# A change to a kernel

A Trainium2 kernel in Tile for eight cores. Each change is traced through the code before it is run; then its result is given, and at the end why.

## The inputs

From the reference program:

~~~python
kernel_name = 'mk_adaln_d2_jaxref_r4_e0c72a'
~~~

The reference program's inputs, by name, type and shape, before any split over the cores:

~~~text
L0_attn_x: bfloat16 [2, 2048, 256]
L0_attn_W_kv_down: bfloat16 [256, 128]
L0_attn_W_k_up: bfloat16 [128, 256]
L0_attn_W_v_up: bfloat16 [128, 256]
L0_attn_W_q: bfloat16 [256, 256]
L0_attn_W_q_rope: bfloat16 [256, 32]
L0_attn_W_k_rope: bfloat16 [128, 32]
L0_attn_W_o: bfloat16 [256, 256]
L0_ffn_gate_w: bfloat16 [256, 8]
L0_ffn_gate_b: bfloat16 [8]
L0_ffn_w1: bfloat16 [8, 256, 256]
L0_ffn_b1: bfloat16 [8, 256]
L0_ffn_w2: bfloat16 [8, 256, 256]
L0_ffn_b2: bfloat16 [8, 256]
L0_ffn_w3: bfloat16 [8, 256, 256]
L0_ffn_b3: bfloat16 [8, 256]
L0_c: bfloat16 [2, 256]
L0_wmod: bfloat16 [256, 1536]
L1_attn_W_A: bfloat16 [16, 256]
L1_attn_W_V: bfloat16 [256, 256]
L1_attn_W_O: bfloat16 [256, 256]
L1_attn_b_O: bfloat16 [256]
L1_ffn_W_r: bfloat16 [256, 256]
L1_ffn_W_k: bfloat16 [256, 256]
L1_ffn_W_v: bfloat16 [256, 256]
L1_ffn_mu_r: bfloat16 [256]
L1_ffn_mu_k: bfloat16 [256]
L1_c: bfloat16 [2, 256]
L1_wmod: bfloat16 [256, 1536]
~~~

## The kernel

This version passes the check below.

~~~python
from contextlib import ExitStack
import ml_dtypes
import numpy as np
from concourse import mybir
import concourse.bass as bass
BF = mybir.dt.bfloat16
F16 = mybir.dt.float16
F32 = mybir.dt.float32
F32R = mybir.dt.float32r
A = mybir.ActivationFunctionType
ALU = mybir.AluOpType
AX = mybir.AxisListType
G8 = [list(range(8))]
SHIFT = 16.0
ISQ = float(1.0 / np.sqrt(48.0))
EPS = 1e-5
KR = 64
NSEM = 32
NB = 8
def input_shard_spec():
    heads = (None, ("core_b", "hbm"))
    return {
        "L0_attn_x": ("core_a", None, None),
        "L0_c": ("core_a", None),
        "L1_c": ("core_a", None),
        "L0_attn_W_q": heads,
        "L0_attn_W_k_up": heads,
        "L0_attn_W_v_up": heads,
    }
def _rope_tables():
    inv = (np.float32(1.0) / np.power(np.float32(10000.0), np.arange(0, 32, 2, dtype=np.float32) / np.float32(32))).astype(np.float32)
    fr = np.outer(np.arange(2048, dtype=np.float32), inv).astype(np.float32)
    c, s = np.cos(fr).astype(np.float32), np.sin(fr).astype(np.float32)
    cc = np.concatenate([c, c], -1).reshape(16, 128, 32).transpose(1, 0, 2)
    ss = np.concatenate([-s, s], -1).reshape(16, 128, 32).transpose(1, 0, 2)
    return np.ascontiguousarray(np.stack([cc, ss], 1)).astype(np.float32)
def kernel(tc, ins, outs):
    with ExitStack() as es:
        _body(es, tc, tc.nc, ins, outs[0])
def _body(es, tc, nc, ins, out):
    ins = {k: v[tuple(slice(None) for _ in v.shape)] for k, v in ins.items()}
    V = nc.vector
    shp = es.enter_context(tc.sbuf_pool(name="shared", bufs=1))
    def sh(name, shape, dt=F32):
        return shp.tile(shape, dt, name=name)
    osend = [sh(f"osend{c}", [128, 8, 128], F16) for c in range(2)] * 2
    orv = sh("orv", [128, 4, 8, 128], F16)
    zs, zall = sh("zs", [8, 3]), sh("zall", [8, 8, 3])
    vs, vall = sh("vs", [128, 16]), sh("vall", [128, 8, 16])
    wl = [sh(f"wl{i}", [128, 8, 2, 256], BF) for i in range(3)]
    ze = sh("ze", [16, 512], BF)
    zst, zstall = sh("zst", [16, 2]), sh("zstall", [16, 8, 2])
    bds, bdr = sh("bds", [128, 8], BF), sh("bdr", [128, 8, 8], BF)
    ys = [sh(f"ys{c}", [128, 256], BF) for c in range(4)]
    fs, fall = sh("fs", [8, 1]), sh("fall", [8, 8, 1])
    redo = sh("redo", [1, 1], mybir.dt.int32)
    shared = [orv, zall, vall, zstall, bdr, fall] + wl
    cc = es.enter_context(tc.collective(replica_groups=G8, shared_outs=[t[:] for t in shared], sems=NSEM))
    es.enter_context(tc.manual_schedule())
    semi = [0]
    def a2a(dst, src):
        s = cc.sems[semi[0]]
        semi[0] += 1
        i = cc.remote_dma_broadcast_einops(dst, src, remote_sem=s, rearrange="R p S f -> S p R f")
        cc.wait_inc(s, i, acquire=[dst])
    def ag(dst, src, block=False):
        s = cc.sems[semi[0]]
        semi[0] += 1
        i = cc.remote_dma_broadcast_einops(dst, src, remote_sem=s, repeat="R p f -> S p R f")
        cc.wait_inc(s, i, acquire=[dst], block_collective=block)
    pid = nc.partition_id()
    tabs = {}
    def table(name, data):
        if name not in tabs:
            h = nc.inline_tensor(data, name=name)
            tabs[name] = h[tuple(slice(None) for _ in data.shape)]
        return tabs[name]
    X = dict(osend=osend, orv=orv, zs=zs, zall=zall, vs=vs, vall=vall, wl=wl, ze=ze, zst=zst, zstall=zstall, bds=bds, bdr=bdr, ys=ys, a2a=a2a, ag=ag, pid=pid, table=table, redo=redo)
    with ExitStack() as e1:
        _pass(e1, tc, nc, ins, out, X, False)
    flag = nc.values_load(redo[0:1, 0:1], min_val=0, max_val=1 << 20)
    with tc.If(flag > 0):
        V.memset(orv[0:8, 0, 0, 0:1], 0.0)
        for t in (wl[0], ys[0], ys[1], ys[2], ys[3]):
            V.memset(t[0:8].rearrange("p e k o -> p (e k o)")[:, 0:1] if t is wl[0] else t[0:8, 0:1], 0.0)
        V.tensor_copy(fs[:], orv[0:8, 0, 0, 0:1])
        ag(fall[:], fs[:], block=True)
        with ExitStack() as e2:
            _pass(e2, tc, nc, ins, out, X, True)
def _pass(es, tc, nc, ins, out, X, safe):
    V, S_, P_, T_ = nc.vector, nc.scalar, nc.gpsimd, nc.tensor
    osend, orv, zs, zall, vs, vall, wl, ze, zst, zstall, bds, bdr, ys, a2a, ag, pid, table = (X[k] for k in "osend orv zs zall vs vall wl ze zst zstall bds bdr ys a2a ag pid table".split())
    cp = es.enter_context(tc.sbuf_pool(name="const", bufs=1))
    up_ = es.enter_context(tc.sbuf_pool(name="upool", bufs=4))
    w1p = es.enter_context(tc.sbuf_pool(name="work1", bufs=1))
    wp = es.enter_context(tc.sbuf_pool(name="work", bufs=2))
    ees = es.enter_context(ExitStack())
    ep = ees.enter_context(tc.sbuf_pool(name="early", bufs=1))
    ewm = ees.enter_context(tc.sbuf_pool(name="ewm", bufs=1))
    ew1p = ees.enter_context(tc.sbuf_pool(name="ew1", bufs=1))
    ewp = ees.enter_context(tc.sbuf_pool(name="ework", bufs=2))
    pp = ees.enter_context(tc.sbuf_pool(name="pexp", bufs=4))
    zdp = es.enter_context(tc.tile_pool(name="zdram", bufs=1, space=bass.MemoryType.DRAM))
    ps = es.enter_context(tc.psum_pool(name="ps_s", bufs=2))
    po = es.enter_context(tc.psum_pool(name="ps_o", bufs=1))
    pw = es.enter_context(tc.psum_pool(name="ps_w", bufs=3))
    def ct(name, shape, dt=F32):
        return cp.tile(shape, dt, name=name)
    def et(name, shape, dt=F32):
        return ep.tile(shape, dt, name=name)
    def lt(name, shape, dt=F32):
        return lp_.tile(shape, dt, name=name)
    def wt(name, shape, dt=F32):
        return wp.tile(shape, dt, name=name, tag=name)
    def ew1(name, shape, dt=F32):
        return ew1p.tile(shape, dt, name=name, tag=name)
    def ewt(name, shape, dt=F32):
        return ewp.tile(shape, dt, name=name, tag=name)
    def pwt(shape, dt=F32):
        return pw.tile(shape, dt, name="w", tag="w")
    def pst(shape, dt=F32):
        return ps.tile(shape, dt, name="S", tag="S")
    mm = T_.matmul
    orecv = [orv[:, c] for c in range(4)]
    wl1f = wl[1][:].rearrange("p e k o -> p (e k o)")
    wl0f = wl[0][:].rearrange("p e k o -> p (e k o)")
    v1r = wl1f[:, 0:2048].rearrange("p (r f) -> p r f", r=8)
    cvr = wl1f[:, 2048:4096].rearrange("p (r f) -> p r f", r=8)
    zeall = wl[2][0:16].rearrange("p e k o -> p e (k o)")
    y2 = orv[:].rearrange("p c r f -> p (c r f)").bitcast(BF).rearrange("p (c r f) -> p c r f", c=2, r=8)
    yr = [wl0f[:, 2048 * c:2048 * c + 2048].rearrange("p (r f) -> p r f", r=8) for c in range(2)] + [y2[:, c] for c in range(2)]
    M = {}
    nc.scalar.preload_act_table_set("natural_log_exp_and_others")
    b4 = (pid // 4) * 4
    rr = pid % 4
    def ident(name, dt):
        h = table(name + "_tab", np.eye(128, dtype=np.float32 if dt == F32 else ml_dtypes.bfloat16))
        t = ct(name, [128, 128], dt)
        nc.scalar.dma_start(out=t[:], in_=h)
        return t
    c_sb = ct("c_sb", [4, 128], BF)
    nc.sync.dma_start(out=c_sb[0:2, :], in_=ins["L0_c"][0].rearrange("(k p) -> k p", k=2))
    nc.sync.dma_start(out=c_sb[2:4, :], in_=ins["L1_c"][0].rearrange("(k p) -> k p", k=2))
    idb = ident("idb", BF)
    xx = et("xx", [128, 16, 256], BF)
    xv = ins["L0_attn_x"][0].rearrange("(t p) d -> p t d", p=128)
    nc.sync.dma_start(out=xx[:, 0:4, :], in_=xv[:, 0:4, :])
    wm0 = ewm.tile([128, 2, 1536], BF, name="wm0", tag="wm")
    w0r = ins["L0_wmod"].rearrange("(k p) n -> p k n", k=2)
    nc.sync.dma_start(out=wm0[:, :, 0:512], in_=w0r[:, :, 0:512])
    wkd = et("wkd", [128, 2, 128], BF)
    nc.scalar.dma_start(out=wkd[:], in_=ins["L0_attn_W_kv_down"].rearrange("(k p) n -> p k n", k=2))
    up = et("up", [128, 160], BF)
    nc.scalar.dma_start(out=up[:, 0:64], in_=ins["L0_attn_W_k_up"])
    nc.scalar.dma_start(out=up[:, 64:96], in_=ins["L0_attn_W_k_rope"])
    nc.scalar.dma_start(out=up[:, 96:160], in_=ins["L0_attn_W_v_up"])
    wq = et("wq", [128, 2, 96], BF)
    nc.sync.dma_start(out=wq[:, :, 0:64], in_=ins["L0_attn_W_q"].rearrange("(k p) n -> p k n", k=2))
    nc.sync.dma_start(out=wq[:, :, 64:96], in_=ins["L0_attn_W_q_rope"].rearrange("(k p) n -> p k n", k=2))
    idf = ident("idf", F32)
    cmask = ct("cmask", [128, 128], BF)
    cm = np.where(np.arange(128)[None, :] >= np.arange(128)[:, None], 0.0, -1e30).astype(ml_dtypes.bfloat16)
    nc.sync.dma_start(out=cmask[:], in_=table("cm_tab", cm))
    rope = et("rope", [128, 2, 16, 32])
    rtab = table("rope_tab", _rope_tables())
    nc.sync.dma_start(out=rope[:, :, 0:4], in_=rtab[:, :, 0:4])
    nc.sync.dma_start(out=xx[:, 4:8, :], in_=xv[:, 4:8, :])
    nc.sync.dma_start(out=rope[:, :, 4:16], in_=rtab[:, :, 4:16])
    nc.sync.dma_start(out=xx[:, 8:12, :], in_=xv[:, 8:12, :])
    nc.sync.dma_start(out=wm0[:, :, 512:1536], in_=w0r[:, :, 512:1536])
    nc.sync.dma_start(out=xx[:, 12:16, :], in_=xv[:, 12:16, :])
    xo = ct("xo", [128, 4, 256], BF)
    nc.sync.dma_start(out=xo[:], in_=ins["L0_attn_x"][0].rearrange("(c r p) d -> p r c d", c=4, r=4)[:, bass.ds(rr, 1), :, :].rearrange("p r c d -> p (r c) d"))
    wo = ct("wo", [128, 4, 256], BF)
    V.memset(wo[:], 0.0)
    wor = ins["L0_attn_W_o"].rearrange("(g h d) n -> h d g n", g=4, h=4)
    for h in range(4):
        nc.sync.dma_start(out=wo[32 * h:32 * h + 16, :, :], in_=wor[h])
    gwb = et("gwb", [128, 2, 8], BF)
    nc.sync.dma_start(out=gwb[:], in_=ins["L0_ffn_gate_w"].rearrange("(k p) e -> p k e", k=2))
    gbb = ct("gbb", [8, 1], BF)
    nc.sync.dma_start(out=gbb[:], in_=ins["L0_ffn_gate_b"].unsqueeze(1))
    brow = et("brow", [48, 128], BF)
    for i in range(3):
        nc.sync.dma_start(out=brow[16 * i:16 * i + 16, :], in_=ins[f"L0_ffn_b{i + 1}"].rearrange("e (k p) -> (e k) p", k=2))
    for i in range(3):
        w = wl[i]
        for k in range(2):
            nc.sync.dma_start(out=w[:, :, k, :], in_=ins[f"L0_ffn_w{i + 1}"].rearrange("e (k p) o -> k p e o", k=2)[k])
    b3r = ct("b3r", [128, 2048], BF)
    nc.sync.dma_start(out=b3r[:], in_=ins["L0_ffn_b3"].rearrange("e o -> (e o)").partition_broadcast(128))
    raw = {}
    for n in ("L1_attn_W_V", "L1_attn_W_O", "L1_ffn_W_r", "L1_ffn_W_k", "L1_ffn_W_v"):
        raw[n] = et("raw_" + n, [128, 2, 256], BF)
        nc.sync.dma_start(out=raw[n][:], in_=ins[n].rearrange("(f p) n -> p f n", f=2))
    wa_raw = et("wa_raw", [16, 256], BF)
    nc.sync.dma_start(out=wa_raw[:], in_=ins["L1_attn_W_A"])
    mu_raw = et("mu_raw", [4, 128], BF)
    nc.sync.dma_start(out=mu_raw[0:2, :], in_=ins["L1_ffn_mu_r"].rearrange("(k p) -> k p", k=2))
    nc.sync.dma_start(out=mu_raw[2:4, :], in_=ins["L1_ffn_mu_k"].rearrange("(k p) -> k p", k=2))
    bor = et("bor", [128, 256], BF)
    nc.sync.dma_start(out=bor[:], in_=ins["L1_attn_b_O"].partition_broadcast(128))
    sel = ct("sel", [16, 4])
    seltab = np.zeros((8, 16, 4), np.float32)
    for i in range(8):
        for hq in range(4):
            seltab[i, 4 * (i % 4) + hq, hq] = 1.0
    nc.sync.dma_start(out=sel[:], in_=table("sel_tab", seltab.reshape(128, 4))[bass.ds(pid * 16, 16)])
    epsT = ct("epsT", [128, 1])
    V.memset(epsT[:], EPS)
    onesb = ct("onesb", [128, 128], BF)
    V.memset(onesb[:], 1.0)
    omean = ct("omean", [128, 128])
    V.memset(omean[:], 1.0 / 256.0)
    qkp = [et(f"qkp{i}", [128, 4, 2, 2, 128], F32R) for i in range(1)]
    vaug = et("vaug", [128, 16, 4, 32], F16)
    for i in range(1):
        for o in (0, 112):
            P_.memset(qkp[i][:, :, :, :, o:o + 16].bitcast(F32), 0.0)
            P_.memset(qkp[i][:, :, 1, :, o:o + 1].bitcast(F32), 1.0)
            P_.memset(qkp[i][:, :, 0, :, o:o + 1].bitcast(F32), -SHIFT * float(np.sqrt(48.0)))
    P_.memset(vaug[:, 0:4, :, 16:32], 1.0)
    P_.memset(vaug[:, 4:16, :, 16:32], 1.0)
    for c in range(2):
        P_.memset(osend[c][:], 0.0)
    QTc = {}
    KT = [et(f"KT{i}", [128, 2048], F32R) for i in range(2)]
    def rstd_of(o, var, tmp):
        S_.activation(tmp, var, A.Ln, bias=epsT[0:var.shape[0], :])
        S_.activation(o, tmp, A.Exp, scale=-0.5)
    pt = pwt([128, 4], BF)
    T_.transpose(pt[:], c_sb[:], idb[0:4, 0:4])
    cT = ct("cT", [128, 4])
    V.tensor_copy(cT[:], pt[:])
    ce = ct("ce", [128, 4])
    S_.activation(ce[:], cT[:], A.Exp, scale=-1.0)
    V.tensor_scalar(ce[:], ce[:], 1.0, None, ALU.add)
    V.reciprocal(ce[:], ce[:])
    sc_ = ct("sc_", [128, 4])
    V.tensor_tensor(sc_[:], cT[:], ce[:], ALU.mult)
    shl = ct("shl", [128, 2, 4], BF)
    V.tensor_copy(shl[:, 0, :], sc_[:])
    V.tensor_tensor(shl[:, 1, :], sc_[:], shl[:, 0, :], ALU.subtract)
    shb = et("shb", [128, 2, 4, 128], BF)
    P_.tensor_copy(shb[:], shl[:].unsqueeze(3).to_broadcast([128, 2, 4, 128]))
    def modcols(name, wm, layer, blocks):
        p = pwt([128, 16])
        for j in blocks:
            n = 0
            for k in range(2):
                for hl in range(2):
                    mm(p[:, j:j + 1], wm[:, k, 128 * j:128 * j + 128], shl[:, hl, 2 * layer + k:2 * layer + k + 1], start=(n == 0), stop=(n == 3))
                    n += 1
        t = ct(name, [128, 12])
        for j0, j1 in ((0, 4), (6, 12)):
            n = [j for j in blocks if j0 <= j < j1]
            if n:
                V.tensor_copy(t[:, n[0]:n[-1] + 1], p[:, n[0]:n[-1] + 1])
        return t
    def modrow(name, wm, layer, idx, mul=1.0):
        p = pwt([128, 256])
        n = 0
        for k in range(2):
            for hl in range(2):
                mm(p[:], shb[:, hl, 2 * layer + k, :], wm[:, k, 256 * idx:256 * idx + 256], start=(n == 0), stop=(n == 3))
                n += 1
        t = ct(name, [128, 256])
        clampg(t[:], p[:], [128, 256], mul)
        return t
    def clampg(o, g, shape, mul=1.0):
        sg, ab = ew1("cg_s", [128, 256]), ew1("cg_a", [128, 256])
        sg, ab = sg[:, :shape[1]], ab[:, :shape[1]]
        V.tensor_scalar(sg, g, 0.0, 2.0 * mul, ALU.is_ge, ALU.mult)
        V.tensor_scalar(ab, g, -1.0, 0.25, ALU.mult, ALU.max)
        V.tensor_tensor(ab, g, ab, ALU.max)
        V.scalar_tensor_tensor(o, sg, -1.0 * mul, ab, ALU.add, ALU.mult)
    ptd = pwt([128, 2, 128], BF)
    for k in range(2):
        T_.transpose(ptd[:, k, :], wkd[:, k, :], idb[:])
    wdT = et("wdT", [128, 2, 128], BF)
    S_.copy(wdT[:], ptd[:])
    wfc = w1p.tile([128, 2, 2, 256], F32, name="wfc", tag="u0")
    wf = wfc[:, 0]
    V.tensor_copy(wf[:, :, 0:96], wq[:])
    pk = pwt([128, 2, 160])
    for k in range(2):
        mm(pk[:, k, :], wdT[:, k, :], up[:], start=True, stop=True)
    S_.copy(wf[:, :, 96:256], pk[:])
    def prelude(c):
        D = {}
        ts = slice(4 * c, 4 * c + 4)
        pad = qkp[0]
        evs = [S_.copy, V.tensor_copy] if c == 0 else [V.tensor_copy] * 2
        def stats(h):
            if h == 0:
                D["st"], D["mv"] = wt("st", [128, 4, 6]), wt("mv", [128, 4, 2])
            for t in (2 * h, 2 * h + 1):
                V.bn_stats(D["st"][:, t, :], xx[:, 4 * c + t, :])
            for t in (2 * h, 2 * h + 1):
                V.bn_aggr(D["mv"][:, t, :], D["st"][:, t, :])
            if h == 1:
                tmp, D["rstd"] = wt("lnt", [128, 4]), wt("rstd", [128, 4])
                rstd_of(D["rstd"][:], D["mv"][:, :, 1], tmp[:])
        def xtr():
            pxt = pwt([128, 2, 512], BF)
            for t in range(4):
                for k in range(2):
                    T_.transpose(pxt[:, k, 128 * t:128 * t + 128], xx[:, 4 * c + t, 128 * k:128 * k + 128], idb[:])
            D["xT"] = ewt("xT", [128, 2, 512], BF)
            evs[0](D["xT"][:], pxt[:])
        def proj(t):
            if t == 0:
                D["qkv"] = ewt("qkv", [128, 4, 256])
            p = pwt([128, 256])
            n = 0
            for hl in range(2):
                for k in range(2):
                    mm(p[:], D["xT"][:, k, 128 * t:128 * t + 128], whl[:, hl, k, :], start=(n == 0), stop=(n == 3))
                    n += 1
            V.scalar_tensor_tensor(D["qkv"][:, t, :], p[:], D["rstd"][:, t:t + 1], c0[:], ALU.mult, ALU.add)
        def place(eng, qs):
            qkv = D["qkv"]
            nq, q_0 = len(qs), min(qs)
            qk = qkv[:, :, 0:192].rearrange("p t (q f) -> p t q f", q=2)[:, :, q_0:q_0 + nq]
            t1, t2 = ew1(f"t1{q_0}", [128, 4, nq, 32]), ew1(f"t2{q_0}", [128, 4, nq, 32])
            rb = [rope[:, i, ts, :].unsqueeze(2).to_broadcast([128, 4, nq, 32]) for i in range(2)]
            eng.tensor_tensor(t1[:], qk[:, :, :, 64:96], rb[0], ALU.mult)
            eng.tensor_tensor(t2[:, :, :, 0:16], qk[:, :, :, 80:96], rb[1][:, :, :, 0:16], ALU.mult)
            eng.tensor_tensor(t2[:, :, :, 16:32], qk[:, :, :, 64:80], rb[1][:, :, :, 16:32], ALU.mult)
            for q in qs:
                qi = q - q_0
                src = qkv[:, :, 96 * q:96 * q + 64].rearrange("p t (a h d) -> p t a h d", a=2, h=2)
                for a in range(2):
                    eng.tensor_tensor(pad[:, :, q, a, 32:96].rearrange("p t (h d) -> p t h d", h=2), t1[:, :, qi, :].unsqueeze(2).to_broadcast([128, 4, 2, 32]), t2[:, :, qi, :].unsqueeze(2).to_broadcast([128, 4, 2, 32]), ALU.add)
                for h in range(2):
                    eng.tensor_copy(pad[:, :, q, :, 16 + 80 * h:32 + 80 * h], src[:, :, :, h])
        def vput():
            P_.tensor_copy(vaug[:, ts, :, 0:16], D["qkv"][:, :, 192:256].rearrange("p t (h d) -> p t h d", h=4))
        def tr(q, pr):
            if q == 0 and pr == 0:
                QTc[c] = [ewt(f"QT{i}", [128, 512], F32R) for i in range(2)]
            p = pwt([128, 4, 128])
            for t in range(4):
                mm(p[:, t, :], pad[:, t, q, pr, :], idr[:], start=True, stop=True)
            dst = KT[pr][:, 512 * c:512 * c + 512] if q else QTc[c][pr][:]
            evs[(pr + q) % 2](dst, p[:].rearrange("p a b -> p (a b)"))
        def rowmax():
            for t in range(4):
                T = 4 * c + t
                for pr in range(2):
                    for h in range(2):
                        nks = T // 4 + 1
                        mxs = ew1("mxs", [128, 8])
                        for kc in range(nks):
                            w = min(512, 128 * (T + 1) - 512 * kc)
                            p = pwt([128, 512])
                            last = kc == nks - 1
                            mm(p[:, 0:w], QTc[c][pr][64 * h:64 * h + KR, 128 * t:128 * t + 128], KT[pr][64 * h:64 * h + KR, 512 * kc:512 * kc + w], start=True, stop=not last)
                            if last:
                                mm(p[:, w - 128:w], cmask[:], idb[:], start=False, stop=True)
                            V.tensor_reduce(mxs[:, kc:kc + 1], p[:, 0:w], AX.X, ALU.max)
                        mx = ew1("mx", [128, 1])
                        V.tensor_reduce(mx[:], mxs[:, 0:nks], AX.X, ALU.max)
                        o = 112 * h
                        V.tensor_scalar(pad[:, t, 0, pr, o:o + 1], mx[:], -1.0, -SHIFT * float(np.sqrt(48.0)), ALU.mult, ALU.add)
            for pr in range(2):
                tr(0, pr)
            for o in (0, 112):
                V.memset(pad[:, :, 0, :, o:o + 1].bitcast(F32), -SHIFT * float(np.sqrt(48.0)))
        if c == 0:
            def rest():
                place(P_, [1])
                place(V, [0])
            def rest2():
                for pr in range(2):
                    for q in (0, 1):
                        tr(q, pr)
                vput()
                if safe:
                    rowmax()
            M["pl0"] = rest, rest2
            return [lambda: stats(0), lambda: stats(1), xtr] + [lambda t=t: proj(t) for t in range(4)] + [rest]
        return [lambda: stats(0), lambda: stats(1), xtr] + [lambda t=t: proj(t) for t in range(4)] + [lambda: (place(P_, [1]), place(V, [0]), vput()), lambda: None, lambda: None, lambda: tr(1, 0), lambda: tr(1, 1), lambda: tr(0, 0), lambda: (tr(0, 1), rowmax() if safe else None)]
    pl0 = prelude(0)
    for f in pl0[:3]:
        f()
    m0a = modcols("m0a", wm0, 0, [0, 1, 2, 3])
    ca1 = ct("ca1", [128, 2])
    V.tensor_scalar(ca1[:], m0a[:, 2:4], 1.0, None, ALU.add)
    idr = ct("idr", [128, 128], F32R)
    wc = wfc[:, 1]
    for k in range(2):
        V.tensor_scalar(wc[:, k, :], wf[:, k, :], ca1[:, k:k + 1], None, ALU.mult)
    pm = pwt([128, 256])
    for k in range(2):
        mm(pm[:], omean[:], wc[:, k, :], start=(k == 0), stop=(k == 1))
    sab = et("sab", [128, 2, 128])
    P_.tensor_copy(sab[:], m0a[:, 0:2].unsqueeze(2).to_broadcast([128, 2, 128]))
    pc = pwt([128, 256])
    for k in range(2):
        mm(pc[:], sab[:, k, :], wf[:, k, :], start=(k == 0), stop=(k == 1))
    c0 = et("c0", [128, 256])
    S_.copy(c0[:], pc[:])
    V.tensor_tensor(wc[:], wc[:], pm[:].unsqueeze(1).to_broadcast([128, 2, 256]), ALU.subtract)
    whl = et("whl", [128, 2, 2, 256], BF)
    V.tensor_copy(whl[:, 0], wc[:])
    V.tensor_tensor(whl[:, 1], wc[:], whl[:, 0], ALU.subtract)
    V.tensor_copy(idr[:], idf[:])
    x1 = ct("x1", [128, 4, 256])
    h2T = ct("h2T", [128, 2, 512], BF)
    lgT = ct("lgT", [8, 512])
    def layernorm_stats(xin, tag):
        st, mv = wt("st1" + tag, [128, 6]), wt("mv1" + tag, [128, 2])
        tmp, rstd = wt("lnt1" + tag, [128, 1]), wt("rstd1" + tag, [128, 1])
        V.bn_stats(st[:], xin)
        V.bn_aggr(mv[:], st[:])
        rstd_of(rstd[:], mv[:, 1:2], tmp[:])
        return mv, rstd
    def post(c):
        D = {}
        def a0():
            D["p"] = p = pwt([128, 256])
            for R in range(2):
                mm(p[:], orecv[c][:, bass.ds(b4 + R, 1), :].rearrange("p o t -> p (o t)"), wo[:, R, :], start=(R == 0), stop=False)
        def a():
            p = D["p"]
            for R in range(2, 4):
                mm(p[:], orecv[c][:, bass.ds(b4 + R, 1), :].rearrange("p o t -> p (o t)"), wo[:, R, :], start=False, stop=(R == 3))
            t = wt("xt", [128, 256])
            V.tensor_tensor(t[:], p[:], M["ga0"][:], ALU.mult)
            V.tensor_tensor(x1[:, c, :], t[:], xo[:, c, :], ALU.add)
            D["mv"], D["rstd"] = layernorm_stats(x1[:, c, :], "")
        def b():
            D["hn"] = wt("hn", [128, 256])
            V.tensor_scalar(D["hn"][:], x1[:, c, :], D["mv"][:, 0:1], D["rstd"][:], ALU.subtract, ALU.mult)
        def d():
            ph = pwt([128, 2, 128])
            for k in range(2):
                T_.transpose(ph[:, k, :], D["hn"][:, 128 * k:128 * k + 128], idf[:])
            D["hT"] = wt("hT", [128, 2, 128])
            V.tensor_copy(D["hT"][:], ph[:])
            for k in range(2):
                P_.tensor_scalar(h2T[:, k, 128 * c:128 * c + 128], D["hT"][:, k, :], M["cb1"][:, k:k + 1], M["m0b"][:, 6 + k:7 + k], ALU.mult, ALU.add)
        def e():
            pl = pwt([8, 128])
            for k in range(2):
                mm(pl[:], M["gw"][:, k, :], D["hT"][:, k, :], start=(k == 0), stop=(k == 1))
            V.tensor_scalar(lgT[:, 128 * c:128 * c + 128], pl[:], M["lb"][:], None, ALU.add)
        return [a0, a, b, d, e]
    def setup0():
        M["m0b"] = m0b = modcols("m0b", wm0, 0, [6, 7, 8, 9, 10, 11])
        M["cb1"] = cb1 = ct("cb1", [128, 2])
        V.tensor_scalar(cb1[:], m0b[:, 8:10], 1.0, None, ALU.add)
    def setup0b():
        m0b = M["m0b"]
        M["gb0"] = gb0 = ct("gb0", [128, 2])
        clampg(gb0[:], m0b[:, 10:12], [128, 2])
    def setup1():
        gwf = et("gwf", [128, 2, 8])
        V.tensor_copy(gwf[:], gwb[:])
        M["gw"] = gw = ct("gw", [128, 2, 8])
        for k in range(2):
            V.tensor_scalar(gw[:, k, :], gwf[:, k, :], M["cb1"][:, k:k + 1], None, ALU.mult)
        plb = pwt([8, 1])
        for k in range(2):
            mm(plb[:], gwf[:, k, :], M["m0b"][:, 6 + k:7 + k], start=(k == 0), stop=(k == 1))
        M["lb"] = lb = ct("lb", [8, 1])
        V.tensor_tensor(lb[:], plb[:], gbb[:], ALU.add)
        M["wm1"] = ewm.tile([128, 2, 1536], BF, name="wm1", tag="wm")
        nc.sync.dma_start(out=M["wm1"][:], in_=ins["L1_wmod"].rearrange("(k p) n -> p k n", k=2))
    def bias_setup():
        pb = pwt([128, 48], BF)
        T_.transpose(pb[:], brow[:], idb[0:48, 0:48])
        M["bT"] = ct("bT", [128, 48])
        V.tensor_copy(M["bT"][:], pb[:])
        V.tensor_scalar(b3r[:], b3r[:], -1.0, None, ALU.mult)
    u3 = ct("u3", [128, 4, 8, 256], BF)
    def mlp(c0, n):
        D = {}
        na = [0]
        npt = [0]
        w = 128 * n
        def bank(shape):
            npt[0] += 1
            return pst(shape) if M["acts"] and npt[0] % 3 == 0 else pwt(shape)
        def lay(li, e):
            D[li, e] = u = up_.tile([128, 2, w], BF, name=f"u{li}", tag=f"u{li}")
            p = bank([128, 2, w])
            for ob in range(2):
                for k in range(2):
                    rhs = D[0, e][:, k, :] if li else h2T[:, k, 128 * c0:128 * c0 + w]
                    mm(p[:, ob, :], wl[li][:, e, k, 128 * ob:128 * ob + 128], rhs, start=(k == 0), stop=(k == 1))
            for ob in range(2):
                b = M["bT"][:, 16 * li + 2 * e + ob:16 * li + 2 * e + ob + 1]
                na[0] += 1
                if na[0] % 4 < M["acts"]:
                    S_.activation(u[:, ob, :], p[:, ob, :], A.Relu, bias=b)
                else:
                    V.tensor_scalar(u[:, ob, :], p[:, ob, :], b, 0.0, ALU.add, ALU.max)
        def lay3(e):
            if n == 2:
                p = bank([128, 2, 256])
                for c in range(2):
                    for k in range(2):
                        mm(p[:, c, :], D[1, e][:, k, 128 * c:128 * c + 128], wl[2][:, e, k, :], start=(k == 0), stop=(k == 1))
                V.tensor_tensor(u3[:, c0:c0 + 2, e, :], p[:], b3r[:, 256 * e:256 * e + 256].unsqueeze(1).to_broadcast([128, 2, 256]), ALU.max)
            elif e % 2:
                p = bank([128, 2, 256])
                for i in range(2):
                    for k in range(2):
                        mm(p[:, i, :], D[1, e - 1 + i][:, k, :], wl[2][:, e - 1 + i, k, :], start=(k == 0), stop=(k == 1))
                V.tensor_tensor(u3[:, c0, e - 1:e + 1, :], p[:], b3r[:, 256 * e - 256:256 * e + 256].rearrange("p (a b) -> p a b", a=2), ALU.max)
        L = []
        for t in range(12):
            if t < 8:
                L.append(lambda t=t: lay(0, t))
            if 2 <= t < 10:
                L.append(lambda t=t: lay(1, t - 2))
            if 4 <= t:
                L.append(lambda t=t: lay3(t - 4))
        return L
    def wtrans(n):
        p = pwt([128, 2, 2, 128], BF)
        for f in range(2):
            for k in range(2):
                T_.transpose(p[:, k, f, :], raw[n][:, f, 128 * k:128 * k + 128], idb[:])
        return p[:].rearrange("p k f n -> p k (f n)")
    def l1setup():
        def a():
            M["m1"] = m1 = modcols("m1", M["wm1"], 1, [0, 1, 2, 3, 6, 7, 8, 9])
            M["m1p"] = m1p = ct("m1p", [128, 12])
            V.tensor_scalar(m1p[:, 2:4], m1[:, 2:4], 1.0, None, ALU.add)
            V.tensor_scalar(m1p[:, 8:10], m1[:, 8:10], 1.0, None, ALU.add)
        def b():
            M["ga1"] = modrow("ga1", M["wm1"], 1, 2)
        def d():
            M["gb1"] = modrow("gb1", M["wm1"], 1, 5, 0.5)
        def e():
            pmu = pwt([128, 4], BF)
            T_.transpose(pmu[:], mu_raw[:], idb[0:4, 0:4])
            M["mu"], M["omu"] = ct("mu", [128, 4]), ct("omu", [128, 4])
            V.tensor_copy(M["mu"][:], pmu[:])
            V.tensor_scalar(M["omu"][:], M["mu"][:], -1.0, 1.0, ALU.mult, ALU.add)
            pwa = pwt([128, 2, 16], BF)
            for k in range(2):
                T_.transpose(pwa[:, k, :], wa_raw[:, 128 * k:128 * k + 128], idb[0:16, 0:16])
            M["waT"] = ct("waT", [128, 2, 16], BF)
            V.tensor_copy(M["waT"][:], pwa[:])
        def f():
            M["wvT"] = ct("wvT", [128, 2, 256], BF)
            S_.copy(M["wvT"][:], wtrans("L1_attn_W_V"))
        def g(n, src, row):
            M[n] = ct(n, [128, 2, 256], BF)
            V.tensor_tensor(M[n][:], wtrans(src), M[row][:].unsqueeze(1).to_broadcast([128, 2, 256]), ALU.mult)
            if row == "ga1":
                M["gbo"] = ct("gbo", [128, 256])
                P_.tensor_tensor(M["gbo"][:], M["ga1"][:], bor[:], ALU.mult)
        def h(i, n):
            a, b = ct(f"rk{i}a", [128, 2, 256], BF), ct(f"rk{i}b", [128, 2, 256], BF)
            p = wtrans(n)
            for k in range(2):
                V.tensor_scalar(a[:, k, :], p[:, k, :], M["mu"][:, 2 * i + k:2 * i + k + 1], None, ALU.mult)
                S_.activation(b[:, k, :], p[:, k, :], A.Copy, scale=M["omu"][:, 2 * i + k:2 * i + k + 1])
            M[f"rk{i}"] = (a, b)
        return [a, b, d, e, f, lambda: g("woT", "L1_attn_W_O", "ga1"), lambda: g("wcT", "L1_ffn_W_v", "gb1"), lambda: h(0, "L1_ffn_W_r"), lambda: h(1, "L1_ffn_W_k")]
    steps = [(c, kt) for c in range(4) for kt in range(4 * c + 4)]
    live = {}
    Oc = {}
    def q0of(c, kt):
        return max(0, (kt - 4 * c) * 128)
    def scores(i, pr):
        c, kt = steps[i]
        q0 = q0of(c, kt)
        S = pst([128, 2, 512])
        for h in range(2):
            mm(S[:, h, q0:], KT[pr][64 * h:64 * h + KR, 128 * kt:128 * kt + 128], QTc[c][pr][64 * h:64 * h + KR, q0:512], start=True, stop=(kt < 4 * c))
        if kt >= 4 * c:
            for h in range(2):
                mm(S[:, h, q0:q0 + 128], idb[:], cmask[:], start=False, stop=True)
        P = pp.tile([128, 2, 512], BF, name="P", tag="P")
        S_.activation(P[:, :, q0:], S[:, :, q0:], A.Exp, scale=ISQ)
        live[i, pr] = P
    def pv(i):
        c, kt = steps[i]
        q0 = q0of(c, kt)
        if kt == 0:
            Oc[c] = po.tile([128, 512], F32, name="O", tag="O")
        for h in range(4):
            mm(Oc[c][32 * h:32 * h + 32, q0:], vaug[:, kt, h, :], live[i, h // 2][:, h % 2, q0:], start=(kt == 0), stop=(kt == 4 * c + 3))
        del live[i, 0], live[i, 1]
    rng = ct("rng", [128, 4, 2])
    def normalize(c):
        oT = ew1("oT", [128, 16, 32])
        V.transpose(oT[:].rearrange("p a b -> p (a b)"), Oc[c][:])
        rc = wt("rc", [128, 16])
        V.reciprocal(rc[:], oT[:, :, 16])
        V.tensor_reduce(rng[:, c, 0:1], oT[:, :, 16], AX.X, ALU.min)
        V.tensor_reduce(rng[:, c, 1:2], oT[:, :, 16], AX.X, ALU.max)
        on = ew1("on", [128, 16, 32], F16)
        V.tensor_tensor(on[:], oT[:], rc[:].unsqueeze(2).to_broadcast([128, 16, 32]), ALU.mult)
        V.transpose(osend[c][:, bass.ds(b4, 4), :].rearrange("p a b -> p (a b)"), on[:].rearrange("p a b -> p (a b)"))
        a2a(orecv[c], osend[c][:])
    pl1, pl2, pl3 = prelude(1), prelude(2), prelude(3)
    setups = [lambda: M.update(ga0=modrow("ga0", wm0, 0, 2)), setup0, setup0b, setup1, bias_setup]
    p0, p1, p2, p3 = post(0), post(1), post(2), post(3)
    def mix(*qs):
        out, qs = [], [list(q) for q in qs]
        n = max(len(q) for q in qs)
        for t in range(n):
            for q in qs:
                k0, k1 = len(q) * t // n, len(q) * (t + 1) // n
                out += q[k0:k1]
        return out
    ls = l1setup()
    m01 = mlp(0, 2)
    M["acts"] = 0
    bg = {
        0: pl1[10:] + pl2[:3],
        1: pl2[3:8] + pl3[:3] + setups[:1] + pl2[10:],
        2: mix(pl3[3:8] + pl3[10:], setups[1:]) + mix(p0, ls[:3]),
        3: mix(p1, ls[3:]) + mix(p2, m01[:NB]),
    }
    pl0[-1:] = []
    pl0r, pl0t = M["pl0"]
    for f in pl0[3:]:
        f()
    pl0r()
    for f in pl1[:7]:
        f()
    pl0t()
    pl1[7]()
    scores(0, 0)
    scores(0, 1)
    done = 0.0
    for i, (c, kt) in enumerate(steps):
        n = 4 * c + 4
        if kt == 0:
            q, left, acc = bg[c], len(bg[c]), 0.0
            tot = sum(512 - q0of(c, k) for k in range(n))
        last = kt == n - 1
        def pump(frac):
            while q and (left - len(q)) < (acc + frac * (512 - q0of(c, kt))) / tot * left:
                q.pop(0)()
        if last:
            while q:
                q.pop(0)()
        if i + 1 < len(steps):
            scores(i + 1, 0)
            pump(0.5)
            scores(i + 1, 1)
        pv(i)
        if last:
            normalize(c)
        pump(1.0)
        acc += 512 - q0of(c, kt)
    def run(L):
        for f in L:
            f()
    ees.close()
    lp_ = es.enter_context(tc.sbuf_pool(name="late", bufs=1))
    lw = es.enter_context(tc.sbuf_pool(name="lwork", bufs=2))
    def lw2(name, shape, dt=F32):
        return lw.tile(shape, dt, name=name, tag=name)
    v1s = lt("v1s", [128, 8, 256], BF)
    cvs = lt("cvs", [128, 8, 256], BF)
    P_.memset(v1s[:], 0.0)
    P_.memset(cvs[:], 0.0)
    m01 = m01[NB:]
    M["acts"] = 3
    m2 = mlp(2, 1)
    m3 = mlp(3, 1)
    run(m01)
    run(p3[:2])
    run(m2[:4])
    run(p3[2:3])
    run(m2[4:8])
    run(p3[3:4])
    run(m2[8:12])
    run(p3[4:])
    okm, okn = ct("okm", [128, 4, 2]), ct("okn", [128, 1])
    V.tensor_scalar(okm[:, :, 0], rng[:, :, 0], 1e-30, None, ALU.is_ge)
    V.tensor_scalar(okm[:, :, 1], rng[:, :, 1], 1e30, None, ALU.is_le)
    V.tensor_reduce(okn[:], okm[:].rearrange("p a b -> p (a b)"), AX.X, ALU.add)
    okb = ct("okb", [128, 1], BF)
    V.tensor_scalar(okb[:], okn[:], -1.0, 8.0, ALU.mult, ALU.add)
    pbad = pwt([8, 1])
    mm(pbad[:], onesb[:, 0:8], okb[:], start=True, stop=True)
    M["bad"] = ct("bad", [8, 1])
    V.tensor_copy(M["bad"][:], pbad[:])
    ng = ct("ng", [8, 1])
    V.tensor_reduce(zs[:, 0:1], lgT[:], AX.X, ALU.max)
    V.tensor_scalar(ng[:], zs[:, 0:1], -1.0, None, ALU.mult)
    ejunk = lt("ejunk", [8, 512])
    S_.activation(ejunk[:], lgT[:], A.Exp, bias=ng[:], accum_out=zs[:, 1:2])
    V.tensor_copy(zs[:, 2:3], M["bad"][:])
    ag(zall[:], zs[:])
    run(m2[12:] + m3[:3])
    zown = ct("zown", [8, 4, 2])
    V.tensor_copy(zown[:], zall[:, bass.ds(b4, 4), 0:2])
    if not safe:
        nbad = ct("nbad", [8, 1])
        V.tensor_reduce(nbad[:], zall[:, :, 2], AX.X, ALU.add)
        V.tensor_copy(X["redo"][:], nbad[0:1, :])
    zm, zd = ct("zm", [8, 1]), ct("zd", [8, 4])
    V.tensor_reduce(zm[:], zown[:, :, 0], AX.X, ALU.max)
    V.tensor_scalar(zd[:], zown[:, :, 0], zm[:], None, ALU.subtract)
    S_.activation(zd[:], zd[:], A.Exp)
    run(m3[3:5])
    V.tensor_tensor(zd[:], zd[:], zown[:, :, 1], ALU.mult)
    zz = ct("zz", [8, 1])
    V.tensor_reduce(zz[:], zd[:], AX.X, ALU.add)
    S_.activation(zz[:], zz[:], A.Ln)
    run(m3[5:7])
    V.tensor_tensor(zz[:], zz[:], zm[:], ALU.add)
    lp = lt("lp", [8, 512])
    V.tensor_scalar(lp[:], lgT[:], zz[:], None, ALU.subtract)
    run(m3[7:9])
    plt = pwt([128, 4, 8])
    for c in range(4):
        T_.transpose(plt[:, c, :], lp[:, 128 * c:128 * c + 128], idf[0:8, 0:8])
    lk = ct("lk", [128, 4, 8])
    V.tensor_copy(lk[:], plt[:])
    mx8 = ct("mx8", [128, 4, 8])
    for c in range(4):
        V.max(mx8[:, c, :], lk[:, c, :])
    ind = ct("ind", [128, 4, 8], BF)
    V.tensor_tensor(ind[:], lk[:], mx8[:, :, 1:2].to_broadcast([128, 4, 8]), ALU.is_ge)
    wtk = ct("wtk", [128, 4, 8])
    S_.activation(wtk[:], lk[:], A.Exp)
    run(m3[9:11])
    wgt = ct("wgt", [128, 4, 8], BF)
    V.tensor_tensor(wgt[:], wtk[:], ind[:], ALU.mult)
    run(m3[11:13])
    pit = pwt([8, 4, 128], BF)
    for c in range(4):
        T_.transpose(pit[:, c, :], ind[:, c, :], idb[:])
    indT = ct("indT", [8, 4, 128], BF)
    V.tensor_copy(indT[:], pit[:])
    pws = pwt([128, 8])
    for c in range(4):
        mm(pws[:], onesb[:], wgt[:, c, :], start=(c == 0), stop=(c == 3))
    wsum = ct("wsum", [128, 8])
    V.tensor_copy(wsum[:], pws[:])
    wb = ct("wb", [128, 8, 2])
    V.tensor_tensor(wb[:], M["bT"][:, 32:48].rearrange("p (e k) -> p e k", e=8), wsum[:].unsqueeze(2).to_broadcast([128, 8, 2]), ALU.mult)
    pv_ = po.tile([128, 2, 8, 2], F32, name="O", tag="O")
    def vmm(h, e, cs):
        for ob in range(2):
            for c in cs:
                mm(pv_[:, h, e, ob:ob + 1], u3[:, c, e, 128 * ob:128 * ob + 128], wgt[:, c, e:e + 1], start=(c == cs[0]), stop=(c == cs[-1]))
    rest = m3[13:]
    for i in range(max(len(rest), 8)):
        if i < len(rest):
            rest[i]()
        if i < 8:
            vmm(0, i, (0, 1, 2))
    V.tensor_tensor(wb[:], pv_[:, 0], wb[:], ALU.add)
    for e in range(8):
        vmm(1, e, (3,))
    V.tensor_tensor(vs[:].rearrange("p (e k) -> p e k", e=8), pv_[:, 1], wb[:], ALU.add)
    ag(vall[:], vs[:])
    vt = ct("vt", [128, 16])
    V.tensor_reduce(vt[:], vall[:].rearrange("p r f -> p f r"), AX.X, ALU.add)
    vg = ct("vg", [128, 2, 8])
    V.tensor_tensor(vg[:].rearrange("p k e -> p e k"), vt[:].rearrange("p (e k) -> p e k", e=8), M["gb0"][:].unsqueeze(1).to_broadcast([128, 8, 2]), ALU.mult)
    pv8 = pwt([8, 2, 128])
    for k in range(2):
        T_.transpose(pv8[:, k, :], vg[:, k, :], idf[:])
    vhl = ct("vhl", [8, 2, 256], BF)
    pv8f = pv8[:].rearrange("p a b -> p (a b)")
    S_.copy(vhl[:, 0, :], pv8f)
    V.tensor_tensor(vhl[:, 1, :], pv8f, vhl[:, 0, :], ALU.subtract)
    x2 = lt("x2", [128, 4, 256])
    x2b = lt("x2b", [128, 4, 256])
    x3 = x2b
    h3T = lt("h3T", [128, 2, 512], BF)
    h3R = lt("h3R", [128, 2, 512], BF)
    h4T = lt("h4T", [128, 2, 4, 129], BF)
    ident_act = A.Identity
    def lnT(xin, nm, outs_):
        st, mv = lt(nm + "st", [128, 4, 6]), lt(nm + "mv", [128, 4, 2])
        tmp, rstd, nmr = lt(nm + "tmp", [128, 4]), lt(nm + "rs", [128, 4]), lt(nm + "nm", [128, 4])
        hn = lt(nm + "hn", [128, 4, 256], BF)
        for c in range(4):
            V.bn_stats(st[:, c, :], xin[:, c, :])
            V.bn_aggr(mv[:, c, :], st[:, c, :])
        rstd_of(rstd[:], mv[:, :, 1], tmp[:])
        V.scalar_tensor_tensor(nmr[:], mv[:, :, 0], -1.0, rstd[:], ALU.mult, ALU.mult)
        for c in range(4):
            if c % 2 == 0:
                V.tensor_scalar(hn[:, c, :], xin[:, c, :], mv[:, c, 0:1], rstd[:, c:c + 1], ALU.subtract, ALU.mult)
            else:
                S_.activation(hn[:, c, :], xin[:, c, :], ident_act, scale=rstd[:, c:c + 1], bias=nmr[:, c:c + 1])
        p = [pwt([128, 512], BF) for _ in range(2)]
        for k in range(2):
            for c in range(4):
                T_.transpose(p[k][:, 128 * c:128 * c + 128], hn[:, c, 128 * k:128 * k + 128], idb[:])
        outs_(p)
    px = [pwt([128, 2, 256]) for _ in range(2)]
    for h in range(2):
        for i in range(2):
            for hl in range(2):
                mm(px[h][:, i, :], indT[:, 2 * h + i, :], vhl[:, hl, :], start=(hl == 0), stop=(hl == 1))
        V.tensor_tensor(x2[:, 2 * h:2 * h + 2, :], px[h][:], x1[:, 2 * h:2 * h + 2, :], ALU.add)
    def ev3(p):
        V.tensor_scalar(h3T[:, 0, :], p[0][:], M["m1p"][:, 2:3], M["m1"][:, 0:1], ALU.mult, ALU.add)
        S_.activation(h3T[:, 1, :], p[1][:], ident_act, scale=M["m1p"][:, 3:4], bias=M["m1"][:, 1:2])
        for k in range(2):
            V.tensor_copy(h3R[:, k, :].rearrange("p (g s) -> p g s", s=32), h3T[:, k, :].rearrange("p (g s) -> p g s", s=32)[:, :, ::-1])
    lnT(x2, "l3", ev3)
    P_.tensor_tensor(x2b[:], x2[:], M["gbo"][:].unsqueeze(1).to_broadcast([128, 4, 256]), ALU.add)
    pz = pwt([16, 512])
    for k in range(2):
        mm(pz[:], M["waT"][:, k, :], h3T[:, k, :], start=(k == 0), stop=(k == 1))
    V.tensor_reduce(zst[:, 0:1], pz[:], AX.X, ALU.max)
    nz = ct("nz", [16, 1])
    V.tensor_scalar(nz[:], zst[:, 0:1], -0.25, None, ALU.mult)
    S_.activation(ze[:], pz[:], A.Exp, scale=0.25, bias=nz[:], accum_out=zst[:, 1:2])
    ag(zstall[:], zst[:])
    ag(zeall, ze[:])
    for half in range(2):
        p = pst([128, 4, 2, 4, 16])
        for c in range(2):
            for u in range(4):
                t0 = 128 * (2 * half + c) + 32 * u
                for k in range(2):
                    for hq in range(4):
                        mm(p[32 * hq:32 * hq + 32, :, c, u, :], h3R[:, k, t0:t0 + 32], M["wvT"][:, k, :].rearrange("p (o h d) -> p h o d", o=4, h=4)[:, hq], start=(k == 0), stop=(k == 1))
        (S_.copy if half else V.tensor_copy)(v1s[:, bass.ds(b4, 4), 128 * half:128 * half + 128], p[:].rearrange("p o c u d -> p o (c u d)"))
    a2a(v1r, v1s[:])
    zo = ct("zo", [16, 4, 2])
    V.tensor_copy(zo[:], zstall[:, bass.ds(b4, 4), :])
    zmm, zdd = ct("zmm", [16, 1]), ct("zdd", [16, 4])
    V.tensor_reduce(zmm[:], zo[:, :, 0], AX.X, ALU.max)
    V.tensor_scalar(zdd[:], zo[:, :, 0], zmm[:], None, ALU.subtract)
    S_.activation(zdd[:], zdd[:], A.Exp, scale=0.25)
    zt, zq = ct("zt", [16, 4]), ct("zq", [16, 1])
    V.tensor_tensor(zt[:], zdd[:], zo[:, :, 1], ALU.mult)
    V.tensor_reduce(zq[:], zt[:], AX.X, ALU.add)
    V.reciprocal(zq[:], zq[:])
    zf = ct("zf", [16, 4])
    V.tensor_scalar(zf[:], zdd[:], zq[:], None, ALU.mult)
    sels = lt("sels", [16, 4, 4], BF)
    V.tensor_tensor(sels[:], sel[:].unsqueeze(1).to_broadcast([16, 4, 4]), zf[:].unsqueeze(2).to_broadcast([16, 4, 4]), ALU.mult)
    zp = lt("zp", [4, 128 + 2048], BF)
    P_.memset(zp[:, 0:128], 0.0)
    for R in range(4):
        p = pwt([4, 4, 128])
        mm(p[:].rearrange("p a b -> p (a b)"), sels[:, R, :], zeall[:, bass.ds(b4 + R, 1), :].rearrange("p o t -> p (o t)"), start=True, stop=True)
        dst = zp[:, 128:].rearrange("p (c r f) -> p r c f", c=4, r=4)[:, R]
        (S_.copy if R % 2 else V.tensor_copy)(dst, p[:])
    v1 = lt("v1", [128, 16, 4, 16], BF)
    V.tensor_copy(v1[:].rearrange("p (c r) u d -> p r c (u d)", r=4), v1r[:, bass.ds(b4, 4), :].rearrange("p r (c f) -> p r c f", c=4))
    ztp = lt("ztp", [128, 2144], BF)
    zdr = zdp.tile([4, 2176], BF, name="zdr")
    nc.sync.dma_start(out=zdr[:], in_=zp[:])
    for hq in range(4):
        row = zdr[hq:hq + 1, 1:1 + 2144]
        src = bass.AP(row.tensor, row.offset, [[1, 32], [1, 2144]])
        (nc.sync, nc.scalar)[hq % 2].dma_start(out=ztp[32 * hq:32 * hq + 32, :], in_=src)
    cv = [pst([128, 2, 512]) for _ in range(2)]
    for dl in range(16):
        for u in range(4):
            na = 16 - dl
            w0 = 128 * dl - 32 * u + 96
            for hq in range(4):
                mm(cv[hq // 2][:, hq % 2, 16 * dl:256], ztp[32 * hq:32 * hq + 32, w0:w0 + 128], v1[32 * hq:32 * hq + 32, 0:na, u, :], start=(dl == 0 and u == 0), stop=(dl == 15 and u == 3))
    for hq in range(4):
        src = cv[hq // 2][:, hq % 2, 0:256].rearrange("p (c r d) -> p r c d", c=4, r=4)
        dst = cvs[:, bass.ds(b4, 4), :].rearrange("p r (c h d) -> p h r c d", c=4, h=4)[:, hq]
        (S_.copy if hq % 2 else V.tensor_copy)(dst, src)
    a2a(cvr, cvs[:])
    at = lt("at", [128, 4, 256], BF)
    V.tensor_copy(at[:].rearrange("p c (r f) -> p r c f", r=4), cvr[:, bass.ds(b4, 4), :].rearrange("p r (c f) -> p r c f", c=4))
    pa = [pwt([128, 512], BF) for _ in range(2)]
    aT = lt("aT", [128, 2, 512], BF)
    for k in range(2):
        for c in range(4):
            T_.transpose(pa[k][:, 128 * c:128 * c + 128], at[:, c, 128 * k:128 * k + 128], idb[:])
        (S_.copy if k else V.tensor_copy)(aT[:, k, :], pa[k][:])
    for h in range(2):
        p2_ = pwt([128, 2, 256])
        for i in range(2):
            for k in range(2):
                mm(p2_[:, i, :], aT[:, k, 128 * (2 * h + i):128 * (2 * h + i) + 128], M["woT"][:, k, :], start=(k == 0), stop=(k == 1))
        V.tensor_tensor(x3[:, 2 * h:2 * h + 2, :], p2_[:], x2b[:, 2 * h:2 * h + 2, :], ALU.add)
    def ev4(p):
        V.tensor_scalar(h4T[:, 0, :, 1:129], p[0][:].rearrange("p (c f) -> p c f", c=4), M["m1p"][:, 8:9], M["m1"][:, 6:7], ALU.mult, ALU.add)
        S_.activation(h4T[:, 1, :, 1:129], p[1][:].rearrange("p (c f) -> p c f", c=4), ident_act, scale=M["m1p"][:, 9:10], bias=M["m1"][:, 7:8])
    lnT(x3, "l4", ev4)
    nc.scalar.preload_act_table_set("exp_and_others")
    V.tensor_copy(bds[:].rearrange("p (k c) -> p k c", k=2), h4T[:, :, :, 128])
    ag(bdr[:], bds[:])
    pk_ = [pwt([128, 4, 128]) for _ in range(2)]
    pr_ = [pst([128, 2, 256]) for _ in range(2)]
    def kpart(i):
        for ob in range(2):
            for k in range(2):
                mm(pk_[ob][:], M["rk1"][i][:, k, 128 * ob:128 * ob + 128], h4T[:, k, :, 1 - i:129 - i], start=(i == 0 and k == 0), stop=(i == 1 and k == 1))
    def rgrp(c):
        n = 0
        for i in range(2):
            for k in range(2):
                mm(pr_[c // 2][:, c % 2, :], h4T[:, k, c, 1 - i:129 - i], M["rk0"][i][:, k, :], start=(n == 0), stop=(n == 3))
                n += 1
    kpart(0)
    lin = lt("lin", [128, 2, 20], BF)
    P_.memset(lin[:], 0.0)
    V.tensor_copy(lin[:, :, 1:17].rearrange("p k (c r) -> p r k c", r=4), bdr[:, bass.ds(b4, 4), :].rearrange("p r (k c) -> p r k c", k=2))
    V.tensor_copy(h4T[:, :, :, 0], lin[:, :, bass.ds(rr, 16)].rearrange("p k (c r) -> p k c r", r=4)[:, :, :, 0])
    kpart(1)
    ka = lt("ka", [128, 2, 512], BF)
    for ob in range(2):
        kr = lw2("kr", [128, 512])
        V.tensor_scalar(kr[:], pk_[ob][:].rearrange("p a b -> p (a b)"), 0.0, None, ALU.max)
        S_.activation(ka[:, ob, :], kr[:], A.Square)
    th = lt("th", [128, 2, 512])
    for h in range(2):
        rgrp(2 * h)
        rgrp(2 * h + 1)
        S_.activation(th[:, h, :], pr_[h][:].rearrange("p a b -> p (a b)"), A.Tanh, scale=0.5)
    ov = out.rearrange("b (c r p) d -> c p b r d", c=4, r=4)
    for c in range(4):
        p2_ = pwt([128, 256])
        for k in range(2):
            mm(p2_[:], ka[:, k, 128 * c:128 * c + 128], M["wcT"][:, k, :], start=(k == 0), stop=(k == 1))
        t = lw2("yt", [128, 256])
        V.scalar_tensor_tensor(t[:], th[:, c // 2, 256 * (c % 2):256 * (c % 2) + 256], 1.0, p2_[:], ALU.add, ALU.mult)
        V.tensor_tensor(ys[c][:], t[:], x3[:, c, :], ALU.add)
        ag(yr[c], ys[c][:])
        for b in range(2):
            nc.sync.dma_start(out=ov[c][:, b], in_=yr[c][:, 4 * b:4 * b + 4, :])
~~~

## The check

Each version is built for the chip and then run in the instruction-level simulator with its race detector on. The run must end, and the outputs must be finite and agree with the reference within bounds. A version can fail by a data race, a semaphore race, a deadlock, NaN or inf, wrong values, a read of memory that it has not written, or a refusal by the build. The simulator fills memory that was never written with NaN and refuses most reads of bytes that still belong to an earlier tile. Tile gives a tile its slot at its first write; tiles of one tag take their slots in the order in which the code first writes them, while other ready work may be reordered; a deadlock over slots is found when the kernel is built.

## Change 1, to the kernel above

~~~diff
--- before.py
+++ after.py
@@ -11,7 +11,7 @@
 ALU = mybir.AluOpType
 AX = mybir.AxisListType
 G8 = [list(range(8))]
-SHIFT = 16.0
+SHIFT = 75.0
 ISQ = float(1.0 / np.sqrt(48.0))
 EPS = 1e-5
 KR = 64
@@ -593,7 +593,8 @@
         oT = ew1("oT", [128, 16, 32])
         V.transpose(oT[:].rearrange("p a b -> p (a b)"), Oc[c][:])
         rc = wt("rc", [128, 16])
-        V.reciprocal(rc[:], oT[:, :, 16])
+        V.tensor_scalar(rc[:], oT[:, :, 16], 1e-30, None, ALU.max)
+        V.reciprocal(rc[:], rc[:])
         V.tensor_reduce(rng[:, c, 0:1], oT[:, :, 16], AX.X, ALU.min)
         V.tensor_reduce(rng[:, c, 1:2], oT[:, :, 16], AX.X, ALU.max)
         on = ew1("on", [128, 16, 32], F16)
~~~

### Trace

1. Hunks, in order.
- Hunk 1: `SHIFT` goes from 16.0 to 75.0. It feeds the `P_.memset` of the Q pad, and in `rowmax` the `tensor_scalar` and the restoring `V.memset`. No shape, tag or semaphore changes.
- Hunk 2: `rc` is first written as max(row sum, 1e-30), then inverted in place. It touches `rc` [128,16] and the strided read `oT[:, :, 16]`.

2. The new instruction: `V.tensor_scalar(rc[:], oT[:, :, 16], 1e-30, None, ALU.max)` is an SBUF-to-SBUF VectorE operation with an immediate, and fp32 holds 1e-30. `V.reciprocal(rc[:], rc[:])` then reads those bytes on the same engine. The Trainium skill's VectorE page warns that a same-engine read after write is not made safe by the drain; here Tile tracks the tile and emits the semaphore. `manual_schedule` is not `tile_critical`, and the old pair `V.transpose(oT...)`, `V.reciprocal(...oT...)` relied on that same tracking. The tag `rc` is allocated once per call as before.

3. First-pass exponent. Q carries -75·√48 = -519.6 at column 0 or 112, K carries 1.0, and `scale=ISQ` gives exp(s − 75). At s = 0 this is 2.7e-33, normal in bf16, which shares fp32's exponent range. PSUM sums stay fp32. Query 0 has a single key, so its sum is near 2.7e-33 unless s exceeds about 5.9. Clamped, its `rc` becomes 1e30 and its attention output shrinks to about 0.003 of its proper size. A middle query with 300 keys near s = 0 sums to 8e-31 and is clamped mildly; one with 2048 keys sums to 5.5e-30 and is left alone. So first-pass values are wrong but finite: `on` in F16 holds at most about 1 in the ones columns, with no overflow.

4. Does the clamp hide the bad sums from the guard? `rng` reduces `oT[:, :, 16]`, not `rc`. `okm` tests min ≥ 1e-30, so query 0 fails, `okn` < 8 and `okb` > 0. `pbad` sums over 128 partitions, and `zs[:, 2:3]` is gathered by `ag(zall[:], zs[:])`. Every core sums all eight entries, so all cores take the same branch. The count is at most 8·128·8 = 8192, below 1 << 20. The redo is taken.

5. Does the second pass clamp too? Suspicion: `rowmax` writes -mx − 519.6, giving exp(s − max − 75), again under 1e-30 for short rows. Checking `mx`: it comes from `QTc[c]`, transposed while the pad still holds -519.6, so mx = smax·√48 − 519.6. Then -mx − 519.6 = -smax·√48. The exponent is s − smax and the row sum lies in about [1, 2048]. The clamp is inert and the shift cancels. Any rounding of the pad to F32R is common to the row and also cancels.

6. Chunk carry-over: after `tr(0, pr)`, the memset restores -519.6 at columns 0 and 112, so chunks 1 to 3 start alike. `pad[:, t, 0, pr, o:o + 1]` uses o = 0 for h = 0 and 112 for h = 1, inside rows 64h to 64h+63.

7. Slots in the redo: each chunk allocates `QT0`/`QT1` twice there, with two buffers. For chunk 3, `rowmax` sits about twelfth of 21 in `bg[2]`, before chunk-2 scores that come later in the code; the second write waits for `rowmax`'s own matmuls on the first pair. Two `w` banks await those VectorE copies, `bias_setup` takes the third, and `a0` wants a fourth before the last scores. None of these waits for a later score, so in strict program order that is no cycle. Besides, this branch is built whatever the flag is, slot deadlocks are found at build, and neither hunk alters a slot. The build of the earlier version therefore covers these slots.

8. Semaphores: one pass uses 4 + 2 + 2 + 2 + 1 + 4 = 15. Two passes and the fence use 31, within `NSEM = 32`; index 30 is the last.

9. Cross-pass reuse: peers write `orv` again in pass two. Before the fence, the memsets touch `orv`, `wl[0]` and every `ys`, `fs` copies from `orv`, and `ag(fall[:], fs[:], block=True)` follows. `yr[1]` and `yr[3]` lie in `wl[0]` and `orv` but outside the touched element. Whether the wait covers their output DMAs depends on the granularity of tracking and the branch entry, which the printed lines do not settle. This is the main residual race.

10. Weighing: first-pass wrong values are certain, but they are detected and overwritten by a pass whose sums start at 1. The riskiest new access is the redo's reuse of `orv`, closed by `ag(fall[:], fs[:], block=True)`. The forecast is a pass, with a race in the newly executed branch as the main alternative.

Verdict before the run: it passes the check (chance of passing: 68 in 100).

### Result

The version failed with a data race.

~~~text
concourse.bass_interp.WorkerRaceCondition: Worker process crashed during simulation: 2 (exit code 1), 3 (exit code 1), 6 (exit code 1), 7 (exit code 1)
Worker 2 raised bass_rust.RaceCondition: Multi-core race on orv_99: prior op issued by core 1, current op issued by core 5 (detected on core 1)
WRITE(orv_99) without proper synchronization with prior op READ(orv_99) that updates DMAHW1_88 to 128, but this WRITE only waited on DMAHW1_88 >= 112. The prior op is SDMA packets on HWDGE queue of SP (qSPDynamicHW) engines 0,1,2,3,4,5,6,7,8,9,10,11,12,13,14,15 (#49 on engine 0).
Prior Instruction I-2968 :  SP DMACopy wait:S[DMAHW1_88]>=112 out=[dt.bfloat16@out_set+786432:[[256, 128], [32768, 4], [1, 256]]] in=[dt.bfloat16@orv_99_set+1024:[[4096, 128], [256, 4], [1, 256]]] queue=qSPDynamicHW mode=Copy oob_is_err=True cce_op=AluOpType.bypass single_packet=False ant_dge_precooked=True  update:S[DMAHW1_88]+=16 layer=timed_kernel
Current Instruction I-4346 :  PL RemoteDMABroadcastHostgenTriggerAnt wait:S[DVE_88]>=675 out=[dt.float16@orv_99_set+1024:[[4096, 128], [1, 1024]]] in=[dt.float16@osend1_98_set:[[1024, 128], [1, 1024]]] contiguous_bytes=256 remote_sem=118 remote_sem_name=collective_17_88 local_sem_update=SyncUpdate(sync_type='semaphore', id=147, ant_name='DMAHOSTGEN2_88', update_mode='sem-add-imm', update_value=16, update_reg=None) src_stride_d=256 src_stride_i=262144 src_stride_j=0 dst_stride_s=256 dst_stride_i=262144 dst_stride_j=0 dim_i=128 dim_j=1 dst_shared=False cce=0 cce_dtype=0 replica_group_size=8 port [cut]
Prior Instruction Traceback:
File "kernel.py", line 39, in kernel
_body(es, tc, tc.nc, ins, outs[0])
File "kernel.py", line 80, in _body
_pass(e1, tc, nc, ins, out, X, False)
File "kernel.py", line 933, in _pass
nc.sync.dma_start(out=ov[c][:, b], in_=yr[c][:, 4 * b:4 * b + 4, :])
~~~

## Trying a fix

The message names core 1's first-pass output DMA as the prior read: `orv` from element 1024, `out` from 786432. That is c = 2, b = 1, the second half of `yr[2]`, and it occupies `orecv[1]`. Core 5's second-pass send into `orecv[1]` starts there after only 112 of 128 counts on DMAHW1_88. The fence memset touches `orv[0:8, 0, 0, 0:1]`, read by b = 0 of `yr[2]` alone, so `fs` can leave before the other reads end. Step 9 suspected this fence, for other buffers. The line `SHIFT = 75.0` opens the branch. A repair must make the fence wait for every output DMA. Both halves of `yr[3]`, in chunks 2 and 3, are untouched by the memsets too, as are b = 1 of `yr[0]` and all of `yr[1]` in `wl[0]`. Widening the memsets before `fs` covers them all.

~~~diff
--- before.py
+++ after.py
@@ -81,7 +81,7 @@
     flag = nc.values_load(redo[0:1, 0:1], min_val=0, max_val=1 << 20)
     with tc.If(flag > 0):
-        V.memset(orv[0:8, 0, 0, 0:1], 0.0)
+        V.memset(orv[0:8, :, 0, 0:1], 0.0)
         for t in (wl[0], ys[0], ys[1], ys[2], ys[3]):
-            V.memset(t[0:8].rearrange("p e k o -> p (e k o)")[:, 0:1] if t is wl[0] else t[0:8, 0:1], 0.0)
+            V.memset(t[0:8].rearrange("p e k o -> p (e k o)")[:, 0:4096] if t is wl[0] else t[0:8, 0:1], 0.0)
         V.tensor_copy(fs[:], orv[0:8, 0, 0, 0:1])
         ag(fall[:], fs[:], block=True)
~~~

The first memset now overlaps all four output reads from `orv`, the second all four from `wl[0]`. VectorE makes both writes before it copies `fs`, so each core announces itself only after its eight output DMAs. No slot, space or semaphore total changes. The remaining risk is a second fault in the redo, hidden so far: another first-pass read not ordered before a peer's write, or wrong values with the larger shift. A pass is more likely. Chance of passing: 77 in 100.

The patched version passed the check.

The pass confirms that the wider memsets before `fs` give the order that the check asks for; nothing was run on a chip. The patch cures the fault for the check. The try's "A repair must make the fence wait for every output DMA" asks too much. In pass two each core reloads all of `wl[0]` after its own output reads of it, and its `vs` depends on that data. A peer sends `ys[0]` or `ys[1]` only after it has used every core's `vs` from `vall`. By the code, then, the `wl[0]` half of the patch is a precaution; it was not run apart. Given up is the overlap of the fence send with the output DMAs that the narrow memsets did not wait for. "for other buffers" is false: step 9 names `orv` too, through `yr[3]`, and misses `yr[2]`.

## Why change 1 failed

The deciding rule, from the code, the runs and the settled points: the fence vouches for an output DMA only if something ordered before the fence send has waited for that DMA, or for a later one of its queue on the same engines. Here that wait comes from a VectorE write before the copy into `fs` that overlaps what the DMA reads; a mere read of the same bytes would not wait for it. A wait on a shared semaphore may also cover earlier DMAs, but here it stopped at 112 of 128. Peers cannot see this core's DMAs, and `block_collective=True` holds their later sends only until its fence send has arrived.

Before the change the redo branch was likely skipped, so no second-pass send met these reads.

The read only fills first-pass output, which the redo writes again. A torn read would thus be overwritten later, but the order is missing and the check refuses it.

On a chip. Only the checker objects to this; by the code and the pages no harm to the result on a chip follows (not run).

The trace in hindsight. Step 9 reached the place and left it open: "Whether the wait covers their output DMAs depends on the granularity of tracking". It named `yr[1]` and `yr[3]`, but `in_=yr[c][:, 4 * b:4 * b + 4, :]` gives `yr[0]` and `yr[2]` an untouched b = 1 DMA each. Setting element 0 against elements 1024 to 2047 would have shown, whatever the granularity of the wait, that the printed memset does not touch what that DMA reads, while `orecv[1]` is rewritten early in pass two.

Step 10 then called the reuse of `orv` closed by the fence, though nothing before the fence send had waited for the DMA that the message names.

Step 8's count holds: 15 collectives per pass and the fence at index 15 put chunk 1 of the redo at 17. Steps 3 to 5 rightly have the redo taken and its values repaired, and the patched version's pass agrees. Step 7's expectation that the build succeeds agrees with both runs.

To carry over. When a change makes a rarely taken redo branch run, list every DMA that still reads a buffer peers will rewrite. For each one, check element by element that a write before the fence overlaps it, or that another dependency orders it before the peers' write.
